# Patch embedding, attention and a top-two mixture of experts

A Trainium2 kernel in raw Bass, and a series of changes to it. Each change is traced through the code, then its result is given.

Each engine has its own instruction stream, and semaphores alone order the streams against each other. A pipelined loop first takes the images in 64 pairs through embedding, attention and routing, and a second loop then takes the 64 experts in 32 pairs. For an expert pair the tensor engine transposes the loaded rows into banks 0 or 1 and forms the hidden products in banks 2 or 3 and the results in banks 4 to 7, while the scalar engine copies and applies `Silu` and the vector engine multiplies, weights into `ye` and sums into `ysum`. `combine` uses the one-hot `mate` to move rows of one expert to their partners' places in the next expert. `wait_expert` turns a pair number and a distance back into a count, because each semaphore given to it rises by `each` per pair.

## The inputs

The reference program's inputs, by name, type and shape:

~~~text
x: float32 [128, 3, 196, 196]
txt: float32 [128, 128, 128]
L0_tok_W: float32 [128, 588]
L0_tok_b: float32 [128]
L0_tok_token: float32 [1, 128]
L0_tok_pos: float32 [197, 128]
L0_attn_Wk: float32 [128, 32]
L0_attn_bk: float32 [32]
L0_attn_Wq: float32 [128, 32]
L0_attn_bq: float32 [32]
L0_attn_Wv: float32 [128, 128]
L0_attn_bv: float32 [128]
L0_attn_set_weights: float32 [4]
L0_attn_pos_freqs: float32 [8]
L0_attn_Wg: float32 [128, 128]
L0_attn_bg: float32 [128]
L0_attn_pos_weight: float32 [1]
L0_attn_Wo: float32 [128, 128]
L0_attn_bo: float32 [128]
L0_ffn_gate_w: float32 [64, 128]
L0_ffn_w1: float32 [64, 128, 64]
L0_ffn_w3: float32 [64, 128, 64]
L0_ffn_w2: float32 [64, 64, 128]
L0_ffn_sw1: float32 [128, 128]
L0_ffn_sw3: float32 [128, 128]
L0_ffn_sw2: float32 [128, 128]
~~~

## The kernel

This version passes the check below. Parts that the changes do not touch are left out, as marked.

~~~python
from contextlib import ExitStack
import numpy as np
import concourse.bass as bass
from concourse import mybir
F32 = mybir.dt.float32
BF16 = mybir.dt.bfloat16
I32 = mybir.dt.int32
U32 = mybir.dt.uint32
ALU = mybir.AluOpType
ACT = mybir.ActivationFunctionType
AX = mybir.AxisListType
B, C, H, G = 128, 3, 196, 14
P = H // G
D = 128
NIMG = G * G + 1
NTXT = 128
L = NIMG + NTXT
SETS, PLANES = 4, 8
HF = SETS * PLANES
E, TOPK, CAP, FH = 64, 2, 256, 64
PAIRS = B // 2
TILE = 128
TILES = [(0, TILE), (TILE, NIMG - TILE), (NIMG, NTXT)]
NT = len(TILES)
T1 = TILES[1][1]
BELOW = [L - i * TILE for i in range(NT)]
BEGIN = [sum(BELOW[0:i]) for i in range(NT + 1)]
CP = C * P
XW = G * H
PATCHES = G * G
CHUNKS = [(0, 5), (5, 5), (10, 4)]
COPIES = 3
SHIFT = 5
KROWS = COPIES * CP
W_COL, E_COL, P_COL, T_COL = D, D + 2, D + 4, D + 6
ROW = D + 7
SLOTS = E * CAP
TOKENS = B * L
SPARE = 4 * TILE
LN_EPS = 1e-5
ROUTE = 2.5
SIG_M1 = 1.0 / (1.0 + float(np.exp(1.0)))
PI_LOW = 3.1415925
TWO_PI = float(np.float32(2.0) * np.float32(np.pi))
# ... lines 45 to 47 left out
ROUND = 1.5 * 2.0**23
FAR = 1.0e6
CONST = {}
# ... lines 51 to 55 left out
CW = _at
CFIRST = CONST["below"][0]
def constants():
    t = np.zeros((128, CW), np.float32)
    def put(name, v):
        a, b = CONST[name]
        t[:, a:b] = v
# ... lines 63 to 86 left out
BEHIND = 2
class Pair:
    def __init__(self, c):
        self.c = c
    def back(self, n):
        return Pair(self.c - n)
    @property
    def u(self):
        return self.c % 2
    @property
    def x(self):
        return self.c % 4
    def runs(self, more=0):
        return 0 <= self.c < PAIRS + more
    def count(self):
        return self.c + 1
    def uses(self, of):
        return self.c // of + 1
def first(pair):
    return pair.c == 0
def steps(body, begin, end):
    for k in range(begin, PAIRS + end):
        body(Pair(k))
def wait(eng, sem, pair, back):
    q = pair.back(back)
    if q.runs():
        eng.wait_ge(sem, q.count())
def wait_dma(eng, sems, pair, each, back=0):
    q = pair.back(back)
# ... lines 116 to 118 left out
class Experts:
    def __init__(self, j, m):
        self.j, self.m = j, m
    def number(self):
        return self.j * 4 + self.m
    def next(self):
        return Experts(self.j, self.m + 1)
    @property
    def u(self):
        return self.m % 2
    @property
    def load(self):
        return self.m % 4
    def fixed(self):
        return isinstance(self.j, int)
def expert_pairs(eng, body):
    for n in range(E // 2):
        body(Experts(n // 4, n % 4))
def wait_expert(eng, sem, pair, back=0, each=1):
    n = pair.number() + (1 - back)
    if not pair.fixed() or n > 0:
        eng.wait_ge(sem, n * each)
def is_first(pair):
    return pair.fixed() and pair.number() == 0
def is_last(pair):
    return pair.fixed() and pair.number() == E // 2 - 1
def program(nc, t, out, slots_d):
    ctx = ExitStack()
    with ctx:
        def sb(name, shape, dt=F32):
            return ctx.enter_context(nc.sbuf_tensor(name, shape, dt))
        def sem(name):
            return ctx.enter_context(nc.semaphore(name))
        def sems(name):
            return [sem(f"{name}{u}") for u in range(2)]
        const = sb("const", [128, CW])
        def cst(name, p=128):
            a, b = CONST[name]
            return const[0:p, a:b]
# ... lines 158 to 250 left out
        def part(*shape):
# ... lines 252 to 254 left out
            names = "abcd"[:len(shape)]
            return a.rearrange(f"p ({' '.join(names)}) -> p {' '.join(names)}", **dict(zip(names, shape)))
        spare = sb("spare", [128, 3])
        rows = part(4, 4, ROW)
        w13 = part(4, 2, 2 * FH)
        w2 = part(4, D)
        xe_t = part(2, 4 * TILE)
        ae = part(2, CAP)
        ge = part(2, CAP)
        ecur = sb("ecur", [128, 2, 4])
        esel = part(4)
        ewd = part(4)
        ewm = part(4)
        ew = sb("ew", [128, 2, 4])
        epd = part(4)
        esum = part(4)
# ... lines 271 to 273 left out
        eplace = sb("eplace", [128, 4])
        emate = sb("emate", [128, 4])
        ekept = sb("ekept", [128, 4])
        edump = sb("edump", [128, 4])
        emove = sb("emove", [128, 4])
        etokf = sb("etokf", [128, 2, 4])
        etok = sb("etok", [128, 4, 4], I32)
        ye = part(4, 4, D)
        ysum = part(4, 4, D)
        mate = sb("mate", [128, 4, 4, CAP])
        bank = ctx.enter_context(nc.psum_tensor("bank", [128, 8, 512], F32))
        s_const, s_wload, s_init, s_small = sem("s_const"), sem("s_wload"), sem("s_init"), sem("s_small")
        s_zero = sem("s_zero")
        s_late, s_wtok = sem("s_late"), sem("s_wtok")
        s_pre_v, s_pre_a, s_pre_p, s_pre_pe = sem("s_pre_v"), sem("s_pre_a"), sem("s_pre_p"), sem("s_pre_pe")
        s_setup, s_mask, s_wraw = sem("s_setup"), sem("s_mask"), sem("s_wraw")
        s_xin, s_txt, s_store = sems("s_xin"), sems("s_txt"), sems("s_store")
        s_scat = [sem(f"s_scat{x}") for x in range(4)]
        s_spread = [sems(f"s_spread{n}") for n in range(COPIES)]
        names = """pe_tok pe_th pe_tx pe_k pe_v pe_g pe_sc pe_pf pe_pa0 pe_pa1 pe_ta0 pe_ta1 pe_tx2 pe_f1a  pe_lgt  pe_f3b pe_lg pe_wo pe_o
            v_ht  v_st1 v_mm v_dd v_vs v_ve v_nb v_v v_ma v_mb v_w v_u v_tot v_hb  v_h2 v_st2
             v_max v_lohi v_imax v_idx v_hot v_both v_bp v_c2 v_c4 v_run v_pick v_place v_over v_slot v_fin
              v_sg  v_sinv
            a_d0 a_d1 a_d2 a_h a_xh a_xt a_th a_abs a_sin a_qs a_g a_x2 a_x2t a_lgt a_sl a_lg a_small
            p_rs""".split()
        S = {n: sem(n) for n in names}
        enames = """e_tr e_xt e_z e_silu e_g e_y0 e_sel e_wd e_wm e_w e_cur e_ya e_yb e_comb e_sum
            e_rows e_prep e_psum e_same e_pm e_place e_mate e_mt e_kept e_move e_tok""".split()
        X = {n: sem(n) for n in enames}
        e_load = [sem(f"e_load{i}") for i in range(4)]
        e_add = sems("e_add")
        block = ctx.enter_context(nc.Block())
        N_W = 5
        N_SMALL = 4
        N_LATE = 4 + 2 + 6 + 3
        def first_columns(eng, n):
            b0, count = CHUNKS[n]
            return eng.tensor_copy(cols[:, b0:b0 + count, :], raw[:, 0, :].rearrange("p (t b) -> p b t", b=P)[:, b0:b0 + count, :])
        colr = lambda n: t[n].rearrange("(h o) -> h o", o=1)
        row = lambda n, w: t[n].rearrange("(o h) -> o h", o=1).to_broadcast([128, w])
        @block.sync
        def _(sp):
            def empty_slots(n):
                pieces = SLOTS // 1024
                if n == 0:
                    sp.wait_ge(s_pre_p, 3)
                if 0 <= n < pieces:
                    sp.dma_start(slots_d.rearrange("(n p i) r -> n p i r", p=128, i=8)[n], init_rows[:, :, :]).then_inc(s_init, 16)
                if n == pieces:
                    sp.dma_start(out[TOKENS:TOKENS + SPARE, :].rearrange("(i p) d -> p i d", p=128), init_rows[:, 0:4, 0:D])\
                        .then_inc(s_init, 16)
            def load(q):
                if q.c == 2:
                    sp.wait_ge(S["a_d0"], 1)
                    sp.wait_ge(S["a_d1"], 1)
                    sp.wait_ge(S["a_d2"], 1)
                for i in range(2):
# ... lines 331 to 335 left out
            def text(q):
                wait(sp, S["v_hb"], q, 2)
                txt = t["txt"][2 * q.c:2 * q.c + 2]
                sp.dma_start(h[:, q.u, :, 2, :], txt.rearrange("s p d -> p s d")).then_inc(s_txt[q.u], 16)
# ... lines 340 to 344 left out
            def spread_0(q):
                sp.wait_ge(S["a_d0"], q.count())
                spread(q, 0)
            def spread_1(q):
                sp.wait_ge(S["a_d1"], q.count())
                spread(q, 1)
            def spread_2(q):
                sp.wait_ge(S["a_d2"], q.count())
                spread(q, 2)
# ... lines 354 to 402 left out
            def weights(q):
                n, b = q.number(), q.load
                wait_expert(sp, X["e_y0"], q, 4)
                one = lambda v: (v[n:n + 1] if q.fixed() else v[bass.ds(n, 1)])
                for i in range(2):
                    sp.dma_start(w13[:, b, i, :].rearrange("p (e h) -> p e h", e=2),
                                 one(w13_v[i]).rearrange("o d e h -> (o d) e h")).then_inc(e_load[b], 16)
                sp.dma_start(w2[:, b, :], one(w2_v).rearrange("o k d -> (o k) d")).then_inc(e_load[b], 16)
            def fetch(q):
                n, b = q.number(), q.load
                wait_expert(sp, X["e_tr"], q, 4)
                wait_expert(sp, X["e_prep"], q, 4)
                wait_expert(sp, X["e_tok"], q, 4)
                one = lambda v: (v[n:n + 1] if q.fixed() else v[bass.ds(n, 1)])
                sp.dma_start(rows[:, b, :, :], one(rows_v).rearrange("o p q r -> (o p) q r")).then_inc(e_load[b], 16)
                if not (q.fixed() and q.j == 0):
                    weights(q)
# ... lines 420 to 440 left out
            def rstd(q):
                pool.wait_ge(S["v_ve"], q.count())
                half = 0 if q.runs() else 2 * NT
                g.tensor_tensor(out=rs[:, q.u, half:], in0=ve[:, q.u, half:], in1=neg_half[:, half:], op=ALU.pow).then_inc(S["p_rs"], 1)
            def ready(q):
                if first(q):
                    pool.wait_ge(s_init, 16 * (SLOTS // 1024 + 1))
                pool.wait_ge(S["v_slot"], q.count())
# ... lines 449 to 488 left out
        def _(act):
# ... lines 490 to 495 left out
            def turn_columns_0(q):
                turn_columns(q, 0)
            def turn_columns_1(q):
                wait_dma(act, s_spread[1], q, 2, 1)
                turn_columns(q, 1)
            def turn_columns_2(q):
                wait_dma(act, s_xin, q, 2 * C)
                wait_dma(act, s_spread[2], q, 2, 1)
                turn_columns(q, 2)
            def early(q, n):
                return (q.c, n) in ((0, 2), (0, 1), (0, 0))
# ... lines 507 to 537 left out
            def image_rows(k):
                act.wait_ge(S["pe_th"], k.count())
                a.activation(h[:, k.u, :, 0:2, :], bank[:, 3, :].rearrange("p (s t d) -> p s t d", s=2, t=2),
                             ACT.Copy).then_inc(S["a_h"], 1)
            def normal_2(z):
                act.wait_ge(S["v_nb"], z.back(-BEHIND).count())
# ... lines 544 to 549 left out
            def columns_2(z):
                act.wait_ge(S["pe_tx2"], z.count())
                a.activation(x2_t[:, :, :], bank[:, 1:3, 0:L], ACT.Copy).then_inc(S["a_x2t"], 1)
            def normal_1(k):
                act.wait_ge(S["v_nb"], k.count())
# ... lines 555 to 558 left out
            def logit_columns(z):
                act.wait_ge(S["pe_lgt"], z.count())
                a.activation(lg_t[:, :], bank[:, 2, 0:L], ACT.Copy).then_inc(S["a_lgt"], 1)
            def shared_silu(z):
                act.wait_ge(S["pe_f1a"], z.count())
                a.activation(sl[:, :, :], bank[:, 0:2, 0:L], ACT.Silu).then_inc(S["a_sl"], 1)
            def columns_1(k):
                act.wait_ge(S["pe_tx"], k.count())
                if first(k):
                    act.wait_ge(s_setup, 1)
                a.activation(x_t[:, :, :], bank[:, 1:3, 0:L], ACT.Copy).then_inc(S["a_xt"], 1)
            def logit_rows(z):
                act.wait_ge(S["pe_lg"], z.count())
                a.activation(lg[:, :, :].rearrange("p (s t) e -> p t s e", s=2),
                             bank[:, 6, 0:2 * NT * E].rearrange("p (t s e) -> p t s e", s=2, e=E), ACT.Copy).then_inc(S["a_lg"], 1)
            def angles(k):
                act.wait_ge(S["pe_k"], k.count())
                a.activation(ph_t[:, :], bank[:, 3, 0:L], ACT.Tanh, bias=bkq[:, :]).then_inc(S["a_th"], 1)
# ... lines 577 to 581 left out
            def waves(k):
                act.wait_ge(S["a_abs"], k.count())
                a.activation(kq[:, k.u, 1:3, :], ph_a[:, :, :], ACT.Sin, bias=half_pi[:, :], scale=-PI_LOW)
                a.activation(kq[:, k.u, 0, :], ph_a[:, 0, :], ACT.Sin, bias=half_pi[:, :], scale=-PI_LOW).then_inc(S["a_sin"], 1)
            def weighted_halves(k):
                act.wait_ge(S["a_sin"], k.count())
                for s in range(2):
                    key, query = slice(64 * s, 64 * s + 32), slice(64 * s + 32, 64 * s + 64)
                    a.activation(kq[query, k.u, 0, :], kq[key, k.u, 2, :], ACT.Identity, scale=wcol[key, 4:5])
                    ins = a.activation(kq[key, k.u, 1, :], kq[query, k.u, 2, :], ACT.Identity, scale=wcol[query, 4:5])
                ins.then_inc(S["a_qs"], 1)
            def gate(k):
                act.wait_ge(S["pe_g"], k.count())
                wait(act, S["v_u"], k, 1)
                a.activation(gt[:, :, :], bank[:, 4:6, 0:L], ACT.Tanh, bias=bg_half[:, :], scale=0.5)\
                    .then_inc(S["a_g"], 1)
            def score_parts(z):
                act.wait_ge(S["v_lohi"], z.count())
                a.activation(slo[:, :, :], lo[:, :, :], ACT.Silu)
                a.activation(thi[:, :, :], hi[:, :, :], ACT.Tanh, scale=0.5).then_inc(S["a_small"], 1)
            def body(k):
# ... lines 603 to 607 left out
                if n1.runs():
                    if not early(n1, 2):
                        turn_columns_2(n1)
                if p4.runs():
# ... lines 612 to 616 left out
                if n1.runs():
                    if not early(n1, 1):
                        turn_columns_1(n1)
                if p1.runs():
                    normal_1(p1)
                if p3.runs():
                    normal_2(p3)
                if p1.runs():
                    columns_1(p1)
                if k.runs():
                    image_rows(k)
                if p3.runs():
                    columns_2(p3)
                if n1.runs():
                    if not early(n1, 0):
                        turn_columns_0(n1)
                if p1.runs():
                    angles(p1)
                if p3.runs():
                    logit_columns(p3)
                if p1.runs():
                    distance(p1)
                if p3.runs():
                    logit_rows(p3)
                if p1.runs():
                    waves(p1)
                    gate(p1)
            steps(body, -1, 4)
            def expert(q):
                wait_expert(act, X["e_tr"], q)
                wait_expert(act, X["e_z"], q, 2)
                a.activation(xe_t[:, q.u, :], bank[:, q.u, :], ACT.Copy).then_inc(X["e_xt"], 1)
                wait_expert(act, X["e_z"], q)
                wait_expert(act, X["e_g"], q, 2)
                a.activation(ae[:, q.u, :], bank[:, 2 + q.u, 0:CAP], ACT.Silu).then_inc(X["e_silu"], 1)
            expert_pairs(act, expert)
        @block.tensor
        def _(pe):
            mm = nc.tensor.matmul
            tr = nc.tensor.transpose
            pe.wait_ge(s_const, 16)
            pe.wait_ge(s_pre_v, 1)
            for m in range(SHIFT):
                ins = tr(bank[0:KROWS, (4, 6)[m // 4], (m % 4) * D:(m % 4 + 1) * D], w_pad[:, m, :], ident)
            ins.then_inc(s_pre_pe, 1)
            pe.wait_ge(s_wload, 16 * N_W)
            tr(bank[:, 0, 0:TILE], pos_raw[:, 0, :], ident)
            tr(bank[:, 0, TILE:NIMG], pos_raw[0:T1, 1, :], ident[0:T1, 0:T1])
            tr(bank[:, 1, 0:E], gate_raw[:, :], ident[0:E, 0:E]).then_inc(s_pre_pe, 1)
            def position_products():
                pe.wait_ge(s_pre_a, 3)
                mm(bank[:, 2, 0:L], feat[:, 0:TILE], feat[:, :], start=True, stop=True)
                mm(bank[:, 7, 0:L - TILE], feat[:, TILE:2 * TILE], feat[:, TILE:L], start=True, stop=False,
                   skip_group_check=True)
                mm(bank[:, 7, BELOW[1]:BELOW[1] + BELOW[2]], feat[:, NIMG:L], feat[:, 2 * TILE:L], start=False, stop=True,
                   skip_group_check=True).then_inc(s_pre_pe, 1)
            def token(k):
                wait_dma(pe, s_spread[0], k, 2)
# ... lines 675 to 679 left out
                for m in range(SHIFT):
                    r = slice(0, KROWS if m + (COPIES - 1) * SHIFT < P else KROWS - CP)
                    ins = mm(bank[:, 5, 0:2 * PATCHES], w_tok[r, m, :], xk[r, k.u, :, m, :],
                             start=(m == 0), stop=(m == SHIFT - 1))
                ins.then_inc(S["pe_tok"], 1)
            def gates(y):
                pe.wait_ge(S["v_v"], y.count())
                for s in range(2):
                    ins = mm(bank[:, 4 + s, 0:L], wg[:, :], x_t[:, s, :], start=True, stop=True)
                ins.then_inc(S["pe_g"], 1)
            def token_rows(k):
                pe.wait_ge(S["v_ht"], k.count())
                for s in range(2):
                    for i in range(2):
                        ins = tr(bank[:, 3, (2 * s + i) * D:(2 * s + i + 1) * D], h_t[:, s, i * TILE:(i + 1) * TILE], ident)
                ins.then_inc(S["pe_th"], 1)
            def shared_out(w):
                wait(pe, S["v_ht"], w, -4)
                for s in range(2):
                    for i, (t0, _) in enumerate(TILES):
                        ins = mm(bank[:, 4 + s, i * D:(i + 1) * D], su[:, s, t0:t0 + TILE], sw2[:, :], start=True, stop=True)
                ins.then_inc(S["pe_o"], 1)
            def scores(y):
# ... lines 703 to 714 left out
            def counts(w):
# ... lines 716 to 721 left out
                mm(halves[:, :, :, :], ones[:, :],
                   cum[:, w.u, :, :].rearrange("p j (o e) -> p j o e", o=1).to_broadcast([128, NT, 2, E]),
                   start=False, stop=True).then_inc(S["pe_pf"], 1)
            def position_out(y, s):
                for i in range(NT):
# ... lines 727 to 729 left out
            def position_out_0(y):
                wait(pe, S["a_lg"], y, 2)
                position_out(y, 0)
            def position_out_1(y):
                position_out(y, 1)
# ... lines 735 to 740 left out
            def phase_out_0(y):
                pe.wait_ge(S["v_ma"], y.count())
                phase_out(y, 0)
            def phase_out_1(y):
                phase_out(y, 1)
# ... lines 746 to 752 left out
            def shared_3b(z):
                wait(pe, S["v_fin"], z, 1)
                wait(pe, S["a_g"], z, -2)
                mm(bank[:, 4, 0:L], sw3[:, :], x2_t[:, 1, :], start=True, stop=True).then_inc(S["pe_f3b"], 1)
            def shared_1a(z):
                mm(bank[:, 0, 0:L], sw1[:, :], x2_t[:, 0, :], start=True, stop=True).then_inc(S["pe_f1a"], 1)
            def logits(z):
                pe.wait_ge(S["a_x2t"], z.count())
# ... lines 761 to 763 left out
            def shared_1b(z):
                wait(pe, S["v_h2"], z, -1)
                mm(bank[:, 1, 0:L], sw1[:, :], x2_t[:, 1, :], start=True, stop=True)
            def shared_3a(z):
                mm(bank[:, 3, 0:L], sw3[:, :], x2_t[:, 0, :], start=True, stop=True)
# ... lines 769 to 843 left out
            steps(body, 0, 4)
            def turn(q):
                pe.wait_ge(e_load[q.load], (q.j + (q.m // 4 + 1)) * 64)
                wait_expert(pe, X["e_xt"], q, 2)
                for i in range(4):
                    ins = tr(bank[:, q.u, i * TILE:(i + 1) * TILE], rows[:, q.load, i, 0:D], ident)
                ins.then_inc(X["e_tr"], 1)
            def hidden(q):
                wait_expert(pe, X["e_xt"], q)
                wait_expert(pe, X["e_g"], q, 2)
                for i in range(2):
                    for e in range(2):
                        ins = mm(bank[64 * e:64 * e + 64, 2 + q.u, i * CAP:(i + 1) * CAP],
                                 w13[:, q.load, i, e * FH:(e + 1) * FH], xe_t[:, q.u, e * CAP:(e + 1) * CAP],
                                 start=True, stop=True)
                ins.then_inc(X["e_z"], 1)
            def result(q):
                wait_expert(pe, X["e_g"], q)
                wait_expert(pe, X["e_tok"], q, 2)
                wait_expert(pe, X["e_ya"], q, 2)
                wait_expert(pe, X["e_yb"], q, 2)
                for i in range(2):
                    for e in range(2):
                        r = slice(64 * e, 64 * e + 64)
                        ins = mm(bank[:, 4 + 2 * e + q.u, i * D:(i + 1) * D], ge[r, q.u, i * TILE:(i + 1) * TILE],
                                 w2[r, q.load, :], start=True, stop=True)
                ins.then_inc(X["e_y0"], 1)
            def combine(q, back):
                u, b = (q.m - back) % 2, (q.m - back) % 4
                wait_expert(pe, X["e_mt"], q, back)
                wait_expert(pe, X["e_tok"], q, back)
                wait_expert(pe, X["e_yb"], q, back + 2)
                wait_expert(pe, X["e_ya"], q, back + 1)
                last = is_last(q) and back == 0
                for e, to in ((0, 6 + u), (1, 4 + (1 - u)))[0:1 if last else 2]:
                    for i in range(2):
                        for m in (2 * e, 2 * e + 1):
                            ins = mm(bank[:, to, CAP + i * D:CAP + (i + 1) * D], mate[:, b, m, i * TILE:(i + 1) * TILE],
                                     ye[:, b, m, :], start=(m == 2 * e), stop=(m == 2 * e + 1))
                ins.then_inc(X["e_comb"], 1)
            def expert(q):
                if is_first(q):
                    turn(q)
                    hidden(q)
                if not is_last(q):
                    turn(q.next())
                if not is_first(q):
                    combine(q, 1)
                result(q)
                if not is_last(q):
                    hidden(q.next())
                else:
                    combine(q, 0)
            expert_pairs(pe, expert)
        @block.vector
        def _(dve):
            vv = nc.vector
            TS, TT, STT = vv.tensor_scalar, vv.tensor_tensor, vv.scalar_tensor_tensor
            chain = [0]
            def link(ins):
                chain[0] += 1
                ins.then_inc(s_zero, 1)
                dve.wait_ge(s_zero, chain[0])
            vv.memset(w_pad[:, SHIFT - 1, (COPIES - 1) * CP:KROWS], 0.0)
            vv.memset(h_t[:, :, NIMG:2 * TILE], 0.0)
            vv.memset(cum[:, 0, 0, :], 0.0)
            vv.memset(ones[:, :], 1.0)
            vv.memset(half_pi[:, :], float(np.pi / 2))
            for i in range(4):
                vv.memset(ecur[:, 1, i:i + 1], float(i // 2 - 2))
            for u in range(2):
                vv.memset(st[:, u, 2 * NT:4 * NT, :], 1.0)
            link(vv.memset(feat[:, :], 0.0))
            dve.wait_ge(s_xin[0], 16 * 2 * C)
            first_columns(vv, 1).then_inc(S["a_d1"], 1)
            dve.wait_ge(s_wraw, 16)
            for n in range(COPIES):
                cols = min(SHIFT, P - n * SHIFT)
                ins = vv.tensor_copy(w_pad[:, 0:cols, n * CP:(n + 1) * CP],
                                     w_raw[:, :, n * SHIFT:n * SHIFT + cols].rearrange("h a b -> h b a"))
            ins.then_inc(s_pre_v, 1)
            dve.wait_ge(s_const, 16)
            for x in range(4):
                TS(xs[:, x, :, T_COL], cst("tok"), 2.0 * L * (x - 4), None, ALU.add)
            dve.wait_ge(s_pre_pe, 1)
            for m in range(SHIFT):
                ins = vv.tensor_copy(w_tok[:, m, :], bank[0:KROWS, (4, 6)[m // 4], (m % 4) * D:(m % 4 + 1) * D])
            ins.then_inc(s_wtok, 1)
            dve.wait_ge(s_pre_pe, 2)
            TS(pos_t[:, 1:NIMG], bank[:, 0, 1:NIMG], b_col[:, :], None, ALU.add)
            for s in range(2):
                TS(h_t[:, s, 0:1], bank[:, 0, 0:1], tok_col[:, :], None, ALU.add)
            vv.tensor_copy(gate_t[:, :], bank[:, 1, 0:E])
            l_row = cst("pos", 40)
            dve.wait_ge(s_small, 16 * N_SMALL)
            link(vv.reduce_max(wcol[:, 0:1], setw[:, :], AX.X))
            TS(setx[:, 0:SETS], setw[:, :], wcol[:, 0:1], None, ALU.subtract).then_inc(s_pre_v, 1)
            link(TS(ph[:, 0, :], l_row, freq[:, :], TWO_PI, ALU.mult, ALU.mult))
            link(TS(ph[:, 1, :], ph[:, 0, :], float(1 / (2 * np.pi)), None, ALU.mult))
            link(TS(ph[:, 2, :], ph[:, 1, :], ROUND, None, ALU.add))
            link(TS(ph[:, 1, :], ph[:, 2, :], -ROUND, None, ALU.add))
            link(STT(ph[:, 2, :], ph[:, 1, :], -TP1, ph[:, 0, :], ALU.mult, ALU.add))
            link(STT(ph[:, 3, :], ph[:, 1, :], -TP2, ph[:, 2, :], ALU.mult, ALU.add))
            link(STT(ph[:, 2, :], ph[:, 1, :], -TP3, ph[:, 3, :], ALU.mult, ALU.add))
            link(TS(ph[:, 0, :], ph[:, 2, :], cst("dpos", 40), None, ALU.subtract))
            link(STT(ph[:, 3, :], ph[:, 0, :], -1.0, ph[:, 0, :], ALU.mult, ALU.max))
            link(TS(ph[:, 2, :], ph[:, 3, :], -1.0, float(np.pi / 2), ALU.mult, ALU.add))
            TS(ph[:, 1, :], ph[:, 2, :], -PI_LOW, PI_LOW, ALU.max, ALU.min).then_inc(s_pre_v, 1)
            dve.wait_ge(s_pre_a, 2)
            link(vv.reciprocal(wcol[:, 3:4], wcol[:, 1:2]))
# ... lines 954 to 958 left out
            def finish_setup():
# ... lines 960 to 965 left out
                link(STT(pos_a[:, L:], bank[:, 7, 0:BELOW[1] + BELOW[2]], wcol[:, 6:7], cst("maskn")[:, L:], ALU.mult, ALU.mult))
                vv.memset(wcol[:, 7:8], 0.0).then_inc(s_setup, 1)
            def moments(q):
                wait(dve, S["v_st1"], q, 0)
# ... lines 970 to 973 left out
            def square(q):
                dve.wait_ge(S["v_mm"], q.count())
                TT(dd[:, :], dm[:, :], dm[:, :], ALU.mult).then_inc(S["v_dd"], 1)
            def total(q):
                dve.wait_ge(S["v_dd"], q.count())
                STT(vs[:, :], dd[:, :], D / 4.0, m2[:, :], ALU.mult, ALU.add).then_inc(S["v_vs"], 1)
            def scaled(q):
                dve.wait_ge(S["v_vs"], q.count())
                TS(ve[:, q.u], vs[:, :], 1.0 / D, LN_EPS, ALU.mult, ALU.add).then_inc(S["v_ve"], 1)
            def bias_scale(q):
                dve.wait_ge(S["p_rs"], q.count())
                half = 0 if q.runs() else 2 * NT
                STT(nb[:, q.u, half:], ms[:, q.u, half:], -0.5, rs[:, q.u, half:], ALU.mult, ALU.mult).then_inc(S["v_nb"], 1)
# ... lines 987 to 993 left out
            def indices(w):
                dve.wait_ge(S["v_imax"], w.count())
                TT(xs[:, w.x, :, E_COL:E_COL + 2], topi[:, :, 0:2],
                   cst("absent").rearrange("p (t o) -> p t o", o=1).to_broadcast([128, 2 * NT, 2]), ALU.add).then_inc(S["v_idx"], 1)
# ... lines 998 to 1003 left out
            def either(w):
                dve.wait_ge(S["v_hot"], w.count())
                TT(both[:, 0:2 * NT, :], hot[:, 0, :, :], hot[:, 1, :, :], ALU.add).then_inc(S["v_both"], 1)
            def block_pairs(w):
                dve.wait_ge(S["v_both"], w.count())
                pairs = both[:, 0:2 * NT, :].rearrange("p (j i) e -> p j i e", i=2)
                TT(two[:, :, :], pairs[:, :, 0, :], pairs[:, :, 1, :], ALU.add).then_inc(S["v_bp"], 1)
# ... lines 1011 to 1020 left out
            def mask(y, s, done, b):
                TT(a_t[:, s, 0, :], bank[:, b, 0:L], cst("maskn")[:, 0:L], ALU.mult)
                n = BELOW[1] + BELOW[2]
                TT(a_t[:, s, 1, 0:n], bank[:, b + 1, 0:n], cst("maskn")[:, L:], ALU.mult).then_inc(S[done], 1)
            def mask_0(y):
                mask(y, 0, "v_ma", 6)
            def mask_1(y):
                dve.wait_ge(S["pe_sc"], y.count())
                mask(y, 1, "v_mb", 1)
            def sum_2(w):
                dve.wait_ge(S["v_bp"], w.count())
                wait(dve, S["v_run"], w, 1)
                TT(cum[:, w.u, 1, :], cum[:, w.u, 0, :], two[:, 0, :], ALU.add).then_inc(S["v_c2"], 1)
            def sum_4(w):
                dve.wait_ge(S["v_c2"], w.count())
                TT(cum[:, w.u, 2, :], cum[:, w.u, 1, :], two[:, 1, :], ALU.add).then_inc(S["v_c4"], 1)
            def sum_6(w):
                dve.wait_ge(S["v_c4"], w.count())
                TT(cum[:, 1 - w.u, 0, :], cum[:, w.u, 2, :], two[:, 2, :], ALU.add).then_inc(S["v_run"], 1)
# ... lines 1040 to 1044 left out
            def places(w):
                dve.wait_ge(S["v_pick"], w.count())
                vv.reduce_sum(xs[:, w.x, :, P_COL:P_COL + 2].rearrange("p t r -> p r t"),
                              picked[:, :, :, :], AX.X).then_inc(S["v_place"], 1)
            def over_full(w):
# ... lines 1050 to 1052 left out
                TS(over[:, :, :], place, CAP - 0.5, FAR, ALU.is_gt, ALU.mult)
                STT(slotf[:, :, :], expert, float(CAP), place, ALU.mult, ALU.add).then_inc(S["v_over"], 1)
            def slots(w):
                dve.wait_ge(S["v_over"], w.count())
                TT(slot[:, w.x, :, :], slotf[:, :, :], over[:, :, :], ALU.add).then_inc(S["v_slot"], 1)
            def text_stats(q):
                wait_dma(dve, s_txt, q, 1)
                for i in (2, NT + 2):
                    ins = vv.bn_stats(st[:, q.u, i, :], h[:, q.u, i // NT, i % NT, :])
            def weigh_position(y):
                dve.wait_ge(S["a_g"], y.count())
                dve.wait_ge(S["pe_pa0"], y.count())
                STT(gpos[:, :, :], gt[:, :, :], -1.0, bank[:, 6:8, 0:L], ALU.add, ALU.mult).then_inc(S["v_w"], 1)
            def weigh_sets(y):
                dve.wait_ge(S["pe_ta1"], y.count())
                STT(gsets[:, :, :], gt[:, :, :], 1.0, bank[:, 6:8, 0:L], ALU.add, ALU.mult).then_inc(S["v_u"], 1)
            def mix(y):
                dve.wait_ge(S["v_u"], y.count())
                TT(tot[:, :, :], gsets[:, :, :], gpos[:, :, :], ALU.subtract).then_inc(S["v_tot"], 1)
            def residual(k):
                TT(hbo[:, k.u], h[:, k.u].rearrange("p s t d -> p (s t) d"), xh[:, :, :], ALU.add).then_inc(S["v_hb"], 1)
            def residual_bias(k):
                TT(hbo[:, k.u], hbo[:, k.u], bo_row[:, :].rearrange("p (o d) -> p o d", o=1).to_broadcast([128, 2 * NT, D]),
                   ALU.add)
            def shared_product(z):
                dve.wait_ge(S["pe_f3b"], z.count())
                dve.wait_ge(S["a_sl"], z.count())
                TT(su[:, :, :], sl[:, :, :], bank[:, 3:5, 0:L], ALU.mult)
# ... lines 1081 to 1086 left out
            def second_rows(y):
                dve.wait_ge(S["pe_wo"], y.count())
                TT(h2[:, y.u].rearrange("p (s t) d -> p s (t d)", s=2), bank[:, 0:2, 0:NT * D],
                   hbo[:, y.u].rearrange("p (s t) d -> p s (t d)", s=2), ALU.add).then_inc(S["v_h2"], 1)
            def low_high(z):
                dve.wait_ge(S["v_max"], z.count())
                TS(lo[:, :, :], top[:, :, 0:2], -1.0, None, ALU.min)
                TS(hi[:, :, :], top[:, :, 0:2], -1.0, None, ALU.max).then_inc(S["v_lohi"], 1)
            def second_stats(y):
                dve.wait_ge(S["v_h2"], y.count())
# ... lines 1097 to 1103 left out
            def score_reciprocal(z):
                dve.wait_ge(S["v_lohi"], z.count())
                vv.reciprocal(rlo[:, :, :], lo[:, :, :])
            def score_low(z):
                dve.wait_ge(S["a_small"], z.count())
                STT(sgl[:, :, :], rlo[:, :, :], 0.5 / SIG_M1, slo[:, :, :], ALU.mult, ALU.mult)
            def score(z):
                STT(sg[:, :, :], thi[:, :, :], 1.0, sgl[:, :, :], ALU.add, ALU.mult).then_inc(S["v_sg"], 1)
            def score_sum(z):
                dve.wait_ge(S["v_sg"], z.count())
                STT(ssum[:, :], sg[:, :, 0], 1e-20, sg[:, :, 1], ALU.add, ALU.add)
            def score_inverse(z):
                vv.reciprocal(sinv[:, :], ssum[:, :]).then_inc(S["v_sinv"], 1)
            def gate_weights(z):
                dve.wait_ge(S["v_sinv"], z.count())
# ... lines 1119 to 1191 left out
            steps(body, 0, 4)
            def prepare(q):
                col = lambda c: rows[:, q.load, :, c]
                u = q.u
                dve.wait_ge(e_load[q.load], (q.j + (q.m // 4 + 1)) * 64)
                wait_expert(dve, X["e_prep"], q, 1)
                TS(ecur[:, u, :], ecur[:, 1 - u, :], 2.0, None, ALU.add).then_inc(X["e_cur"], 1)
                TT(esum[:, :], col(E_COL), col(E_COL + 1), ALU.add).then_inc(X["e_sum"], 1)
                TT(ewd[:, :], col(W_COL), col(W_COL + 1), ALU.subtract).then_inc(X["e_wd"], 1)
                TT(epd[:, :], col(P_COL + 1), col(P_COL), ALU.subtract)
                wait_expert(dve, X["e_cur"], q)
                TT(esel[:, :], col(E_COL), ecur[:, u, :], ALU.is_equal).then_inc(X["e_sel"], 1)
                wait_expert(dve, X["e_sum"], q)
                STT(edif[:, :], ecur[:, u, :], -2.0, esum[:, :], ALU.mult, ALU.add).then_inc(X["e_psum"], 1)
                wait_expert(dve, X["e_wd"], q)
                wait_expert(dve, X["e_sel"], q)
                TT(epm[:, :], esel[:, :], epd[:, :], ALU.mult).then_inc(X["e_pm"], 1)
                TT(ewm[:, :], esel[:, :], ewd[:, :], ALU.mult).then_inc(X["e_wm"], 1)
                wait_expert(dve, X["e_psum"], q)
                TS(esame[:, :], edif[:, :], 1.0, -1000.0, ALU.is_equal, ALU.mult).then_inc(X["e_same"], 1)
                wait_expert(dve, X["e_pm"], q)
                TT(eplace[:, :], epm[:, :], col(P_COL), ALU.add).then_inc(X["e_place"], 1)
                wait_expert(dve, X["e_wm"], q)
                TT(ew[:, u, :], ewm[:, :], col(W_COL + 1), ALU.add).then_inc(X["e_w"], 1)
                TT(edump[:, :], cst("dump")[:, 0:4], col(T_COL), ALU.subtract)
                wait_expert(dve, X["e_place"], q)
                wait_expert(dve, X["e_same"], q)
                STT(emate[:, :], eplace[:, :], 1000.0, esame[:, :], ALU.add, ALU.add).then_inc(X["e_mate"], 1)
                wait_expert(dve, X["e_mate"], q)
                TS(ekept[:, :], emate[:, :], CAP - 0.5, None, ALU.is_lt).then_inc(X["e_kept"], 1)
                wait_expert(dve, X["e_comb"], q, 4)
                for i in range(4):
                    ins = TS(mate[:, q.load, i, :], cst("iota"), emate[:, i:i + 1], None, ALU.is_equal)
                ins.then_inc(X["e_mt"], 1)
                wait_expert(dve, X["e_kept"], q)
                TT(emove[:, :], ekept[:, :], edump[:, :], ALU.mult).then_inc(X["e_move"], 1)
                wait_expert(dve, X["e_move"], q)
                TT(etokf[:, u, :], emove[:, :], col(T_COL), ALU.add).then_inc(X["e_prep"], 1)
            def gated(q):
                wait_expert(dve, X["e_silu"], q)
                wait_expert(dve, X["e_y0"], q, 2)
                TT(ge[:, q.u, :], ae[:, q.u, :], bank[:, 2 + q.u, CAP:2 * CAP], ALU.mult).then_inc(X["e_g"], 1)
            def weighted(q):
                wait_expert(dve, X["e_w"], q)
                wait_expert(dve, X["e_y0"], q)
                wait_expert(dve, e_add[0], q, 4, 32)
                wait_expert(dve, e_add[1], q, 4, 32)
                for i in range(4):
                    TS(ye[:, q.load, i, :], bank[:, 4 + 2 * (i // 2) + q.u, (i % 2) * D:(i % 2 + 1) * D],
                       ew[:, q.u, i:i + 1], None, ALU.mult)
                wait_expert(dve, X["e_prep"], q)
                vv.tensor_copy(etok[:, q.load, :], etokf[:, q.u, :]).then_inc(X["e_tok"], 1)
            def finish_even(q):
                wait_expert(dve, X["e_tok"], q)
                if is_first(q):
                    vv.tensor_copy(ysum[:, q.load, 0:2, :], ye[:, q.load, 0:2, :]).then_inc(X["e_ya"], 1)
                    return
                wait_expert(dve, X["e_comb"], q, 1)
                TT(ysum[:, q.load, 0:2, :], bank[:, 4 + q.u, CAP:CAP + 2 * D].rearrange("p (i d) -> p i d", d=D),
                   ye[:, q.load, 0:2, :], ALU.add).then_inc(X["e_ya"], 1)
            def finish_odd(q, back):
                u, b = (q.m - back) % 2, (q.m - back) % 4
                wait_expert(dve, X["e_comb"], q, back)
                TT(ysum[:, b, 2:4, :], bank[:, 6 + u, CAP:CAP + 2 * D].rearrange("p (i d) -> p i d", d=D),
                   ye[:, b, 2:4, :], ALU.add).then_inc(X["e_yb"], 1)
            def expert(q):
                if is_first(q):
                    prepare(q)
                    gated(q)
                    weighted(q)
                    finish_even(q)
                if not is_last(q):
                    prepare(q.next())
                if not is_first(q):
                    finish_odd(q, 1)
                if not is_last(q):
                    gated(q.next())
                if not is_first(q):
                    weighted(q)
                    finish_even(q)
                if is_last(q):
                    finish_odd(q, 0)
            expert_pairs(dve, expert)
_INS = ['x', 'txt', 'L0_tok_W', 'L0_tok_b', 'L0_tok_token', 'L0_tok_pos', 'L0_attn_Wk', 'L0_attn_bk', 'L0_attn_Wq',
        'L0_attn_bq', 'L0_attn_Wv', 'L0_attn_bv', 'L0_attn_set_weights', 'L0_attn_pos_freqs', 'L0_attn_Wg',
        'L0_attn_bg', 'L0_attn_pos_weight', 'L0_attn_Wo', 'L0_attn_bo', 'L0_ffn_gate_w', 'L0_ffn_w1', 'L0_ffn_w3',
        'L0_ffn_w2', 'L0_ffn_sw1', 'L0_ffn_sw3', 'L0_ffn_sw2']
def build(nc, arrays):
    t = {n: nc.dram_tensor(f"in_{n}", a.shape, F32, kind="ExternalInput").ap() for n, a in arrays.items()}
    out = nc.dram_tensor("out_rows", (TOKENS + SPARE, D), F32, kind="ExternalOutput").ap()
    slots_d = nc.dram_tensor("slot_rows", (SLOTS, ROW), F32, kind="Internal").ap()
    program(nc, t, out, slots_d)
def kernel(**inputs):
    import concourse.bacc as _bacc
    from concourse.bass_utils import run_bass_kernel_spmd as _run
    nc = _bacc.Bacc("TRN2", target_bir_lowering=False, num_devices=1)
    arrays = {n: np.ascontiguousarray(inputs[n]) for n in _INS}
    arrays["consts"] = constants()
    build(nc, arrays)
    r = _run(nc, [{f"in_{n}": a for n, a in arrays.items()}], core_ids=[0])
    return r.results[0]["out_rows"][0:TOKENS].reshape(B, L, D)
~~~

## The check

Each version is built for the chip and then run in the instruction-level simulator with its race detector on. The run must end, and the outputs must be finite and agree with the reference within bounds. A version can fail by a data race (a PSUM bank conflict among them), a semaphore race, a deadlock, NaN or inf, wrong values, a read of memory that it has not written, or a refusal by the build. The simulator fills memory that was never written with NaN and refuses most reads of bytes that still belong to an earlier tile.

## Change 1, to the kernel above

~~~diff
--- before.py
+++ after.py
@@ -298,8 +298,9 @@
             p_rs""".split()
         S = {n: sem(n) for n in names}
         enames = """e_tr e_xt e_z e_silu e_g e_y0 e_sel e_wd e_wm e_w e_cur e_ya e_yb e_comb e_sum
-            e_rows e_prep e_psum e_same e_pm e_place e_mate e_mt e_kept e_move e_tok""".split()
+            e_rows e_ye e_prep e_psum e_same e_pm e_place e_mate e_mt e_kept e_move e_tok""".split()
         X = {n: sem(n) for n in enames}
+        F = {n: sem("f_" + n) for n in ("tr", "xt", "z", "silu", "g", "y0")}
         e_load = [sem(f"e_load{i}") for i in range(4)]
         e_add = sems("e_add")
         block = ctx.enter_context(nc.Block())
@@ -642,7 +643,19 @@
                     waves(p1)
                     gate(p1)
             steps(body, -1, 4)
+            def opening():
+                act.wait_ge(F["tr"], 1)
+                a.activation(xe_t[:, 0, 0:CAP], bank[:, 0, 0:CAP], ACT.Copy).then_inc(F["xt"], 1)
+                act.wait_ge(X["e_tr"], 1)
+                a.activation(xe_t[:, 0, CAP:2 * CAP], bank[:, 1, CAP:2 * CAP], ACT.Copy).then_inc(X["e_xt"], 1)
+                act.wait_ge(F["z"], 1)
+                a.activation(ae[0:FH, 0, :], bank[0:FH, 2, 0:CAP], ACT.Silu).then_inc(F["silu"], 1)
+                act.wait_ge(X["e_z"], 1)
+                a.activation(ae[FH:2 * FH, 0, :], bank[FH:2 * FH, 2, 0:CAP], ACT.Silu).then_inc(X["e_silu"], 1)
             def expert(q):
+                if is_first(q):
+                    opening()
+                    return
                 wait_expert(act, X["e_tr"], q)
                 wait_expert(act, X["e_z"], q, 2)
                 a.activation(xe_t[:, q.u, :], bank[:, q.u, :], ACT.Copy).then_inc(X["e_xt"], 1)
@@ -870,6 +883,8 @@
                 ins.then_inc(X["e_y0"], 1)
             def combine(q, back):
                 u, b = (q.m - back) % 2, (q.m - back) % 4
+                if q.number() == 1:
+                    pe.wait_ge(X["e_ye"], 1)
                 wait_expert(pe, X["e_mt"], q, back)
                 wait_expert(pe, X["e_tok"], q, back)
                 wait_expert(pe, X["e_yb"], q, back + 2)
@@ -881,13 +896,37 @@
                             ins = mm(bank[:, to, CAP + i * D:CAP + (i + 1) * D], mate[:, b, m, i * TILE:(i + 1) * TILE],
                                      ye[:, b, m, :], start=(m == 2 * e), stop=(m == 2 * e + 1))
                 ins.then_inc(X["e_comb"], 1)
+            def opening():
+                pe.wait_ge(e_load[0], 64)
+                for e in range(2):
+                    for i in (2 * e, 2 * e + 1):
+                        ins = tr(bank[:, e, i * TILE:(i + 1) * TILE], rows[:, 0, i, 0:D], ident)
+                    ins.then_inc((F["tr"], X["e_tr"])[e], 1)
+                for e in range(2):
+                    pe.wait_ge((F["xt"], X["e_xt"])[e], 1)
+                    for i in range(2):
+                        ins = mm(bank[64 * e:64 * e + 64, 2, i * CAP:(i + 1) * CAP], w13[:, 0, i, e * FH:(e + 1) * FH],
+                                 xe_t[:, 0, e * CAP:(e + 1) * CAP], start=True, stop=True)
+                    ins.then_inc((F["z"], X["e_z"])[e], 1)
+                for e in range(2):
+                    r = slice(64 * e, 64 * e + 64)
+                    pe.wait_ge((F["g"], X["e_g"])[e], 1)
+                    for i in range(2):
+                        ins = mm(bank[:, 4 + 2 * e, i * D:(i + 1) * D], ge[r, 0, i * TILE:(i + 1) * TILE], w2[r, 0, :],
+                                 start=True, stop=True)
+                    ins.then_inc((F["y0"], X["e_y0"])[e], 1)
             def expert(q):
                 if is_first(q):
-                    turn(q)
-                    hidden(q)
+                    opening()
+                    turn(q.next())
+                    hidden(q.next())
+                    return
+                second = q.number() == 1
+                if second:
+                    combine(q, 1)
                 if not is_last(q):
                     turn(q.next())
-                if not is_first(q):
+                if not second:
                     combine(q, 1)
                 result(q)
                 if not is_last(q):
@@ -1254,15 +1293,37 @@
                 wait_expert(dve, X["e_comb"], q, back)
                 TT(ysum[:, b, 2:4, :], bank[:, 6 + u, CAP:CAP + 2 * D].rearrange("p (i d) -> p i d", d=D),
                    ye[:, b, 2:4, :], ALU.add).then_inc(X["e_yb"], 1)
+            def opening(q):
+                for e in range(2):
+                    r = slice(64 * e, 64 * e + 64)
+                    dve.wait_ge((F["silu"], X["e_silu"])[e], 1)
+                    TT(ge[r, 0, :], ae[r, 0, :], bank[r, 2, CAP:2 * CAP], ALU.mult).then_inc((F["g"], X["e_g"])[e], 1)
+                wait_expert(dve, X["e_prep"], q)
+                vv.tensor_copy(etok[:, 0, :], etokf[:, 0, :]).then_inc(X["e_tok"], 1)
+                dve.wait_ge(F["y0"], 1)
+                wait_expert(dve, X["e_w"], q)
+                for i in range(2):
+                    ins = TS(ysum[:, 0, i, :], bank[:, 4, i * D:(i + 1) * D], ew[:, 0, i:i + 1], None, ALU.mult)
+                ins.then_inc(X["e_ya"], 1)
+                for i in range(2):
+                    TS(ye[:, 0, i, :], bank[:, 4, i * D:(i + 1) * D], ew[:, 0, i:i + 1], None, ALU.mult)
+                wait_expert(dve, X["e_y0"], q)
+                for i in range(2, 4):
+                    ins = TS(ye[:, 0, i, :], bank[:, 6, (i - 2) * D:(i - 1) * D], ew[:, 0, i:i + 1], None, ALU.mult)
+                ins.then_inc(X["e_ye"], 1)
             def expert(q):
+                second = q.number() == 1
                 if is_first(q):
                     prepare(q)
-                    gated(q)
-                    weighted(q)
-                    finish_even(q)
+                    opening(q)
+                    prepare(q.next())
+                    gated(q.next())
+                    return
+                if second:
+                    finish_odd(q, 1)
                 if not is_last(q):
                     prepare(q.next())
-                if not is_first(q):
+                if not second:
                     finish_odd(q, 1)
                 if not is_last(q):
                     gated(q.next())
~~~

The change gives the first expert pair an `opening` on three engines that handles its two experts as separate halves, and moves the second pair's `combine` and `finish_odd` earlier. Two things are to be checked: whether the `F` semaphores and `e_ye` order every half's reads after its writes, and whether no two engines touch one bank and quadrant of `bank` together while the halves overlap.

The first expert's transposes raise `F["tr"]` and the second's `X["e_tr"]`. The scalar engine's two copies wait for one each and raise `F["xt"]` and `X["e_xt"]`, which the hidden matmuls await; `z`, `silu`, `g` and `y0` continue this half by half, and each `X` count still gains one for pair 0. `e_tok` now rises before `ye[:, 0]` is written, but `combine` at pair 1 also waits for `e_ye`, raised by the last of four `ye` writes in VectorE's strict FIFO queue. Reads follow writes.

The transposes use banks 0 and 1, and the results banks 4 and 6. In bank 2 the halves hold partitions 0-63 and 64-127, different quadrants, which the Trainium skill's page "PSUM — Partial Sum Buffer" lets two engines use together; inside a half the chain orders them. `turn(q.next())` rewrites bank 1 after the wait for `X["e_xt"]`. The early `combine` writes banks 6 and 5, and the reads of banks 4 and 6 end before `e_ye`. `finish_odd` reads bank 6 after `e_comb`, and `result` at pair 2 waits for `e_yb` of 1.

Verdict: it passes the check.

Result: the version passed the check.

## Change 2, on top of change 1

~~~diff
--- before.py
+++ after.py
@@ -900,7 +900,7 @@
                 pe.wait_ge(e_load[0], 64)
                 for e in range(2):
                     for i in (2 * e, 2 * e + 1):
-                        ins = tr(bank[:, e, i * TILE:(i + 1) * TILE], rows[:, 0, i, 0:D], ident)
+                        ins = tr(bank[:, 0, i * TILE:(i + 1) * TILE], rows[:, 0, i, 0:D], ident)
                     ins.then_inc((F["tr"], X["e_tr"])[e], 1)
                 for e in range(2):
                     pe.wait_ge((F["xt"], X["e_xt"])[e], 1)
~~~

The change makes the tensor engine's `opening` write the transposes of both experts into bank 0, where the second expert's went to bank 1. Two things are to be checked: whether the scalar engine's copy after `X["e_tr"]` reads the bank that those transposes wrote, and whether the copy after `F["tr"]` never reads bank 0 while the tensor engine writes it.

The scalar engine's second copy waits for `X["e_tr"]` and reads `bank[:, 1, CAP:2 * CAP]`. The second pass of the transpose loop, with `i` = 2 and 3, now writes columns 256 to 511 of bank 0. That copy would give the second expert whatever bank 1 held, which is a further fault. It stands behind the first copy in the scalar engine's stream, so the first copy is met earlier.

The first pass writes columns 0 to 255 of bank 0, and its transpose `i` = 1 raises `F["tr"]`. The tensor engine goes on to `i` = 2 and 3 with no wait between. Released by `act.wait_ge(F["tr"], 1)`, the scalar engine reads `bank[:, 0, 0:CAP]` on all 128 partitions; it waits for `X["e_tr"]`, the count for the later two transposes, only after that copy.

The columns are disjoint, but bank and quadrants are the same, and the Trainium skill's page "PSUM — Partial Sum Buffer" counts that as a collision. Nothing orders the read against those writes.

Verdict: it fails with a data race.

Result: the version failed with a data race.

~~~text
PsumBankConflict: PSUM bank conflict (core 0): Activation READ(bank) and the earlier PE WRITE(bank) both use PSUM bank 0, partitions 0-31, and nothing orders them: the earlier instruction is PE instruction #4687 and engine Activation is only synchronized with PE instructions through #4685. Two engines may not access one 2048-byte PSUM bank within the same 32-partition quadrant at the same time, reads included and whether or not their bytes overlap (here partitions 0-127 on PE and 0-127 on Activation): the bank is one single-ported RAM per partition and the hardware does not arbitrate. On trn2 the NEFF runs to completion and NRT reports TRAINIUM_NC_ERROR_TYPE_PSUM_COLLISION (NRT_EXEC_COMPLETED_WITH_ERR, code 1004), a colliding read can return corrupted data and a colliding Activation or DVE write is mostly dropped; measured for every pairing of a PE write, an Activation read or write and a DVE read or write in one block, clean across quadrants and across banks. Order the two with a semaphore wait, or put them on different banks. (neuron-cc's scheduler fences such pairs, in a pass concourse does not run; Tile serializes the accesses to each PSUM bank.)
[cut]
~~~

## Change 3, on top of change 1

~~~diff
--- before.py
+++ after.py
@@ -883,8 +883,6 @@
                 ins.then_inc(X["e_y0"], 1)
             def combine(q, back):
                 u, b = (q.m - back) % 2, (q.m - back) % 4
-                if q.number() == 1:
-                    pe.wait_ge(X["e_ye"], 1)
                 wait_expert(pe, X["e_mt"], q, back)
                 wait_expert(pe, X["e_tok"], q, back)
                 wait_expert(pe, X["e_yb"], q, back + 2)
~~~

The change removes the tensor engine's wait for `e_ye` from `combine`, which applied at the second pair only. Two things are to be checked: whether the vector engine's reads of banks 4 and 6 in `opening` end before the tensor engine writes those banks again, and whether the remaining waits order the matmuls' reads of `ye[:, 0]` after all its writes in `opening`.

At pair 1, `combine(q, 1)` has `u` = 0 and `b` = 0, so its products go to banks 6 and 5. Bank 4 is next written by `combine` at pair 2, after `e_tok` reaches 2, which `weighted` raises behind `opening`; bank 4 holds. For bank 6 the waits left are `e_mt` of 1 and `e_tok` of 1: `e_yb` gives 1 + (1 - 3) = -1 and `e_ya` gives 1 + (1 - 2) = 0, so neither waits. The vector engine reads bank 6 after raising `e_tok`, so bank 6 is unprotected.

In `opening` the copy into `etok` raises `e_tok`; two `ysum` writes and four `ye` writes follow it. `e_mt` comes from `prepare`, earlier still. Between its own opening and `combine`, the tensor engine's `turn` and `hidden` wait only for `e_load` and the scalar engine's `e_xt`.

The first matmul of `combine` reads `ye[:, 0, 0, :]`, whose write is the third instruction after that copy. Nothing orders this read after the write. The matmul needs its operands before it can write bank 6, so the race on `ye` is met first.

Verdict: it fails with a data race.

Result: the version failed with a data race.

~~~text
RaceCondition: Single-core race (core 0)
READ(img) without proper synchronization with prior op WRITE(img) which is DVE instruction #4445, but this READ is only synchronized with DVE instructions through #4442.
Prior Instruction I-22322 : DVE TensorScalarPtr out=[dt.float32@img_set+5776:[[12152, 128], [1, 128]]] in=[dt.float32@bank_set+2048:[[4096, 128], [1, 128]], dt.float32@ew_set:[[8, 128], [1, 1]]] op0=AluOpType.mult reverse0=False op1=AluOpType.bypass reverse1=False apply_transpose=False is_tensor_scalar_addr=False is_scalar_tensor_tensor=False is_tensor_tensor_scan=False negate_second_output=False 
[cut]
~~~
